# A change to a kernel

A Trainium2 kernel in raw Bass. Each change is traced through the code before it is run; then its result is given, and at the end why.

## The inputs

The reference program's inputs, by name, type and shape:

~~~text
x: float32 [64, 64, 16, 16]
L0_conv_gamma1: float32 [64]
L0_conv_beta1: float32 [64]
L0_conv_w1: float32 [64, 64, 3, 3]
L0_conv_gamma2: float32 [64]
L0_conv_beta2: float32 [64]
L0_conv_w2: float32 [64, 64, 3, 3]
L0_conv_pat: int32 [3, 3]
L0_ffn_router_w: float32 [8, 64]
L0_ffn_w1: float32 [8, 682, 64]
L0_ffn_w2: float32 [8, 64, 682]
L0_ffn_w3: float32 [8, 682, 64]
~~~

## The kernel

This version passes the check below. Parts that the changes do not touch are left out, as marked.

~~~python
from contextlib import ExitStack
import concourse.bass as bass
from concourse import mybir
ALU = mybir.AluOpType
ACT = mybir.ActivationFunctionType
AX = mybir.AxisListType
F32 = mybir.dt.float32
F32R = mybir.dt.float32r
BF16 = mybir.dt.bfloat16
I32 = mybir.dt.int32
ROUND = 1.5 * 2.0 ** 23
LEVELS = 15.0
NOT_CHOSEN = -1e30
def conv_moe_kernel(nc, x, gamma1, beta1, w1, gamma2, beta2, w2, pat, router_w, ew1, ew2, ew3, out):
    N, C, H, W = x.shape
    E, HID, _ = ew1.shape
    HW = H * W
    HALF = N // 2
    S = 512
    IMG = S // HW
    NS = HALF * HW // S
    G = S // 128
    GH = 2 * G
    NP = NS // 2
    GP = 2 * GH
    TOK = N * HW
    TAPS = 9
    ROW = C + 2
    T = 512
    TH = T // 2
    REG = TOK + T
# ... lines 32 to 47 stand in the diff
    xv = x.rearrange("(h p i) c a b -> h p c i (a b)", h=2, i=2 * IMG)
    outv = out.rearrange("(h p i) c a b -> h p c i (a b)", h=2, i=2 * IMG)
    xs = nc.dram_tensor("expert_rows", [E * REG + TH, ROW], F32).ap()
    yout = nc.dram_tensor("result_rows", [2 * TOK, C], F32).ap()
    wsc = nc.dram_tensor("expert_w13", [E * 128, WST], F32).ap()
    w2sc = nc.dram_tensor("expert_w2", [E * 128, KT * C], F32).ap()
    with ExitStack() as ctx:
        def sb(name, shape, dt=F32):
# ... lines 56 to 62 stand in the diff
        half_col = sb("half_col", [128, 2])
        fold = sb("fold", [128, C])
        before = sb("before", [128, 128], BF16)
        ident_bf = sb("ident_bf", [128, 128], BF16)
        ones_bf = sb("ones_bf", [128, 128], BF16)
        centre = sb("centre_half", [128, 128])
        first_pref = sb("first_pref", [128, GP, E])
# ... lines 70 to 76 stand in the diff
        xb = sb("x_all", [128, NS * S])
        yb = sb("y_and_rows", [128, NS * GH * ROW])
        rows_all = yb[:, :].rearrange("p (s g r) -> p s g r", s=NS, g=GH)
        cb = sb("conv1_all", [128, NS * S])
# ... lines 81 to 97 left out
        sq = sb("squares", [128, 2, S])
# ... lines 99 to 114 left out
        mm = sb("route_pref", [128, GP])
# ... lines 116 to 118 left out
        base = sb("base", [128, E])
# ... lines 120 to 123 left out
        tm = sb("tile_map_work", [128, 8, LV, E])
        run = sb("tile_map_sums", [128, 2, 2 * LV * E])
        th = sb("half_map_work", [128, 6, E])
        tcol = sb("tile_map_col", [128, 5])
# ... lines 128 to 143 stand in the diff
            n = 1
            for d in shape:
                n *= d
            v = cb[:, free[0]:free[0] + n]
            free[0] += n
            assert free[0] <= NS * S
            if len(shape) == 1:
                return v
            names = "abc"[:len(shape)]
# ... lines 153 to 167 stand in the diff
        gb_in = sem("gamma_beta_in")
        const_p = sem("const_pool")
# ... lines 170 to 179 left out
        y_rdy = sem("y_ready")
        x_res = sem("x_plus_y_done")
# ... lines 182 to 195 left out
        aff_rdy = sem("affine_ready")
# ... lines 197 to 216 left out
        w_in = sem("w13_in")
        w2_in = sem("w2_in")
        wt_ps = sem("w_turned")
        wt_sb = sem("w_stacked")
        w_out = sem("w_out")
        ex_rdy = sem("exp_ready")
        ex_go = sem("exp_go")
        dummy_out = sem("dummy_out")
# ... lines 225 to 239 stand in the diff
        y_sb = sem("y_copied")
        ro_rdy = sem("rows_out_ready")
        yr_sb = sem("y_rows_ready")
        y_out = [sem(f"y_scatter{v}") for v in range(4)]
# ... lines 244 to 252 left out
        def wait_apart(eng, sem_, value):
            eng.wait_ge(sem_, value)
            eng.sem_inc(passed, 1)
        def stripe(t, s):
            return t[:, bass.ds(s * S, S)]
# ... lines 258 to 278 left out
        def tiles(eng, tile):
            for v in range(4):
                tile(v, v, (0, 0, 0), first=v == 0)
            with eng.Fori(1, NF // 4 - 1) as four:
                for v in range(4):
                    tile(4 * four + v, v, (0, 0, 0))
            tile(NF - 4, 0, (0, 0, 0))
            tile(NF - 3, 1, (0, 0, 0))
            tile(NF - 2, 2, (0, 0, 1))
            tile(NF - 1, 3, (0, 1, 1))
            with eng.Fori(NF // 4, NT // 4 - 1) as four:
                for v in range(4):
                    tile(4 * four + v, v, (1, 1, 1))
            tile(NT - 4, 0, (1, 1, 1))
            tile(NT - 3, 1, (1, 1, 1))
            tile(NT - 2, 2, (1, 1, 1), last=2)
# ... lines 295 to 302 stand in the diff
        wmt_ps, wma_ps = bank[5][0:2, 0:C], bank[5][0:C, C:C + 2]
        sqs = [sq[:, :, :], cb[:, 0:2 * S].rearrange("p (u n) -> p u n", u=2)]
        rT_ps, lg_ps, pos_ps = bank[2:4], bank[4][:, 0:GP * E], bank[5][:, 0:(GP + 1) * E]
        fin_ps = [bank[0:2], bank[2:4]]
# ... lines 307 to 311 left out
        def _(sp):
            for p in range(NP):
                if p >= 2:
                    sp.wait_ge(x_in[p % 2], 32 * (p // 2))
# ... lines 316 to 318 left out
                if p == 1:
                    for k, w in enumerate((w1, w2)):
                        sp.dma_start(wc[:, k, :], w.rearrange("o i a b -> o (i a b)")).then_inc(small_in, 16)
                    sp.dma_start(pati[:], pat.rearrange("a b -> (a b)").partition_broadcast(C)).then_inc(small_in, 16)
                    sp.dma_start(rw[:], router_w).then_inc(small_in, 16)
# ... lines 324 to 327 left out
            sp.wait_ge(const_v, 1)
            sp.dma_start(xs[DUMMY:DUMMY + TH, :].rearrange("(p g) c -> p g c", g=2),
                         pad_rows[:]).then_inc(dummy_out, 16)
            def weights_in(e):
                for k, w in enumerate((ew1, ew3)):
                    we = w.rearrange("e h c -> e (h c)")
# ... lines 334 to 347 stand in the diff
            with sp.Fori(0, E - 1) as e:
                sp.wait_ge(wt_ps, 3 * e + 2)
                weights_in(e + 1)
                sp.wait_ge(wt_sb, 3 * e + 3)
                weights2_in(e + 1)
                weights_out(e)
            sp.wait_ge(wt_sb, 3 * E)
# ... lines 355 to 361 stand in the diff
            def load_rows(j, u, two=0):
                sp.wait_ge(split_rdy, j + 1)
                n = T >> two
                for i in range(1 + two):
                    at = tmap[0:1, two, bass.ds(2 * j - 2 * NF + i if two else j, 1)]
                    src = sp.value_load(at, min_val=0, max_val=DUMMY if two else DUMMY - T)
                    sp.dma_start(xrow[u][:, 2 * i:2 * i + n // 128, :],
                                 xs[bass.ds(src, n), :].rearrange("(p g) c -> p g c", g=n // 128)
                                 ).then_inc(xr_in[i][u], 16)
            def load_weights(j, u, two=0, first=False):
                for i in range(1 + two):
# ... lines 373 to 408 stand in the diff
                for k in range(2):
                    sp.dma_start(yk[k][p].rearrange("q (i n) -> q i n", i=2),
                                 yout[p * 4 * S + k * TOK:(p + 1) * 4 * S + k * TOK, :]
                                 .rearrange("(i q g) c -> q i (g c)", i=2, g=GH)).then_inc(yk_in[p], 16)
            for p in range(NP):
                sp.wait_ge(o_rdy, 2 * p + 6)
# ... lines 415 to 417 left out
            sp.wait_ge(o_out, 32 * NP)
        @block.gpsimd
        def _(pool):
# ... lines 421 to 425 left out
            made(nc.gpsimd.affine_select(out=ident[:], in_=ident[:], compare_op=ALU.not_equal, fill=1.0,
                                         base=0, pattern=[[-1, 128]], channel_multiplier=1))
            made(nc.gpsimd.tensor_copy(ident_bf[:], ident[:]))
            made(nc.gpsimd.memset(before[:], 1.0))
            made(nc.gpsimd.affine_select(out=before[:], in_=before[:], compare_op=ALU.is_gt, fill=0.0,
                                         base=0, pattern=[[1, 128]], channel_multiplier=-1))
            iota = lambda t, pattern, base, cm: made(nc.gpsimd.iota(t, pattern=pattern, base=base,
                   channel_multiplier=cm, allow_small_or_imprecise_dtypes=True))
            iota(first_pref[:], [[0, GP], [-1, E]], E, 0)
# ... lines 435 to 441 stand in the diff
            for t in (chosen, rwt, wblk, *qpad):
                ins = nc.gpsimd.memset(t[:], 0.0)
# ... lines 444 to 456 stand in the diff
                if i % (2 * GH) == 0:
# ... lines 458 to 460 left out
                nc.gpsimd.indirect_dma_start(
                    xs, bass.IndirectOffsetOnAxis(ap=slot_all[:, s, k * GH + g:k * GH + g + 1], axis=0),
# ... lines 463 to 494 stand in the diff
                y = yk[1][p].rearrange("p (g c) -> p g c", g=GP)
                nc.gpsimd.tensor_tensor(y, y, gate_of(1, p), ALU.mult).then_inc(g2_rdy, 1)
        @block.scalar
        def _(act):
            act.sem_inc(c1_rdy, 2)
            act.sem_inc(x1_kept, 2)
            act.sem_inc(y_sb, 1)
            act.wait_ge(small_in, 16 * NSMALL)
            nc.scalar.activation(wc[:], wc[:], ACT.Tanh).then_inc(th_rdy, 1)
            def square(p):
                v = p % 2
                for u in range(2):
# ... lines 507 to 511 left out
                    nc.scalar.activation(stripe(yb, s), cen_ps[v][u][:], ACT.Copy).then_inc(y_cen, 1)
# ... lines 513 to 536 left out
            def blocks(k):
# ... lines 538 to 540 left out
                nc.scalar.activation(wblk[64:128, k, :, 64:128], turned[64:128], ACT.Copy).then_inc(wb_rdy, 1)
# ... lines 542 to 552 left out
            def affine(l, s, u):
                act.wait_ge(qp_rdy, s + l * NS + 1)
                nc.scalar.activation(qt[u][:], stripe(cb if l else yb, s), ACT.Relu,
                                     bias=aff[:, l, 1:2], scale=aff[:, l, 0:1]).then_inc(q_rdy, 1)
            def keep_conv1(s, u):
                act.wait_ge(cv_rdy, s + 3)
                nc.scalar.activation(stripe(cb, s), conv_ps[u][:], ACT.Copy).then_inc(c1_rdy, 1)
            act.wait_ge(bva_rdy, 1)
            nc.scalar.activation(bt[:, 0, 1:2], bt[:, 0, 0:1], ACT.Sqrt).then_inc(bsd_rdy, 1)
            act.wait_ge(aff_rdy, 1)
# ... lines 563 to 565 left out
            act.wait_ge(aff_rdy, 2)
            def squares(p):
                for u in range(2):
                    s = 2 * p + u
                    act.wait_ge(x1_rdy, s + 3)
                    nc.scalar.activation(stripe(xb, s), x1[u][:], ACT.Copy).then_inc(x1_kept, 1)
                for u in range(2):
                    act.wait_ge(rT_rdy, 2 * p + u + 1)
                    nc.scalar.activation(sq[:, u, :], rT_ps[u][:], ACT.Square).then_inc(rs_rdy, 1)
            def route(p, first=False, last=0):
                act.wait_ge(rsd_rdy, 2 * p + 1)
                nc.scalar.activation(st[:, 1, :], st[:, 0, :], ACT.Sqrt).then_inc(rsd_rdy, 1)
                if not last:
# ... lines 579 to 595 stand in the diff
                nc.scalar.activation(w2s[0:HR, HT, :], w_bank(2)[0:HR, HT * C:KT * C],
                                     ACT.Copy).then_inc(wt_sb, 1)
                if last != 1:
# ... lines 599 to 604 left out
            nc.scalar.activation(lg[:], lg[:], ACT.Exp).then_inc(ex_rdy, 1)
# ... lines 606 to 626 stand in the diff
                    copy_y(j - 1, 1 - u)
                for k in range(KT):
                    silu(j, k)
                if last != 1:
                    copy_xT(j + 1, 1 - u)
# ... lines 632 to 643 left out
        def _(dve):
            class Chain:
                base = 0
                def begin(self, n=0, per=0):
                    self.at, self.k, self.per = n, 0, per
                    return self
                def __call__(self, ins, *between):
# ... lines 651 to 654 left out
                    dve.wait_ge(self.sem, self.base + self.at * self.per + self.k)
                def end(self):
# ... lines 657 to 666 left out
            dve.sem_inc(mul_rdy, 3)
# ... lines 668 to 689 left out
            V.tensor_reduce(wmax[:], wc[:], AX.X, ALU.max, apply_absolute_value=True).then_inc(wm_rdy, 1)
# ... lines 691 to 696 left out
            V.tensor_copy(wmax_spread[:], wmax_row[:].broadcast_to([2, C])).then_inc(wmr_rdy, 1)
# ... lines 698 to 709 left out
            def spread(p):
# ... lines 711 to 714 left out
                V.tensor_copy(wide[:], st[:, 2, :].unsqueeze(2).broadcast_to([128, GP, C])).then_inc(rstd_rdy, 1)
                c.end()
            def norm(p, u):
# ... lines 718 to 720 left out
                V.tensor_tensor(stripe(yb, s), stripe(yb, s), bc_ps[u][:], ALU.mult).then_inc(y_rdy, 1)
            def stats0(p):
                for u in range(2):
                    s = 2 * p + u
                    dve.wait_ge(y_rdy, s + 2)
                    V.bn_stats(bn[:, 0, s, :], stripe(yb, s)).then_inc(st_rdy, 1)
# ... lines 727 to 740 left out
            dve.wait_ge(st_rdy, NS)
# ... lines 742 to 745 left out
            V.tensor_copy(rwt[64:128, E:2 * E], bank[7][64:128, 0:E]).then_inc(rwt_rdy, 1)
            def batch_norm(l, of):
# ... lines 748 to 767 left out
                V.scalar_tensor_tensor(aff[:, l, 1:2], gb[:, 2 * l + 1:2 * l + 2], LEVELS, t[:, 3:4],
                                       ALU.mult, ALU.subtract).then_inc(aff_rdy, 1)
            q_chain = chain("vector_quant")
            def quant_round(l, s, u):
                dve.wait_ge(q_rdy, s + l * NS + 1)
                V.tensor_scalar(qt[u][:], qt[u][:], LEVELS, ROUND, ALU.min, ALU.add).then_inc(q_chain.sem, 1)
            def quant_pad(l, s, u):
                dve.wait_ge(q_chain.sem, s + l * NS + 1)
                dve.wait_ge(cv_rdy, s + l * NS + 1)
# ... lines 777 to 790 left out
            pipelined(dve, lambda s, u: quantise(0, s, u),
                      lambda s, u: None if isinstance(s, int) and s == 0 else stats1(s - 1, 1 - u), NS)
            stats1(NS - 1, 1)
            batch_norm(1, 1.0 / (LEVELS * LEVELS))
            r_chain = chain("vector_route")
# ... lines 796 to 802 stand in the diff
                                       ALU.mult, ALU.add).then_inc(x1_rdy, 1)
            def of_pair(t, p):
                v = t[:, bass.ds(2 * p, 2)]
# ... lines 806 to 864 left out
            V.memset(mm[:], 0.0).then_inc(ex_go, 1)
# ... lines 866 to 875 stand in the diff
            one(V.tensor_copy(begin[:, 1:LV, :], cum[:, 0:LV - 1, :]))
            one(V.tensor_tensor(tiles_of, cum, begin, ALU.subtract))
            Z = LV * E
# ... lines 879 to 903 left out
            V.tensor_copy(twide[:, 0, :], tcol[:, 2:3].broadcast_to([128, 128])).then_inc(map_rdy, 1)
            dve.wait_ge(mapT_rdy, 1)
            V.tensor_scalar(expert_of[:, 0, :], bank[5][:, 128:256], -1.0, float(E), ALU.mult, ALU.add)
# ... lines 907 to 915 stand in the diff
            less_before(less, nh)
            place(ah, inh, less, nh, first, TH, region[:, 0, :], expert_no[:, 0, :], 1)
            one(V.tensor_scalar(tcol[:, 4:5], tcol[:, 4:5], -float(DUMMY), float(DUMMY), ALU.mult, ALU.add))
            V.tensor_tensor(tcol[:, 1:2], tcol[:, 1:2], tcol[:, 4:5], ALU.add)
            V.tensor_copy(twide[:, 1, :], tcol[:, 3:4].broadcast_to([128, 128])).then_inc(map_rdy, 1)
# ... lines 921 to 923 left out
            V.tensor_scalar(tmap[:, 3, :], bank[5][0:1, 384:512], 128.0, None, ALU.mult).then_inc(tmap_rdy, 1)
            d_chain = chain("vector_split")
            def split(j, u, two=0):
                c = d_chain.begin(j, 1)
                dve.wait_ge(xr_in[0][u], (j - u) * 8 + 16)
                if two:
# ... lines 930 to 936 stand in the diff
                    ins = V.tensor_scalar(second[u][:, n * i:n * i + n], xrow[u][:, n * i:n * i + n, C + 1],
                                          expert_of[:, two, at], float(TOK), ALU.not_equal, ALU.mult)
# ... lines 939 to 977 stand in the diff
            one(V.reciprocal(g0, gsum[:]))
# ... lines 979 to 984 left out
            def add(p):
                for u in range(2):
                    s = 2 * p + u
                    dve.wait_ge(fin_rdy, s + 9)
                    V.tensor_tensor(stripe(xb, s), stripe(xb, s), fin_ps[p % 2][u][:], ALU.add).then_inc(o_rdy, 1)
# ... lines 990 to 997 left out
        def _(pe):
            mm = nc.tensor.matmul
# ... lines 1000 to 1006 left out
            def centred(p):
                for u in range(2):
# ... lines 1009 to 1012 left out
                    mm(cen_ps[p % 2][u][:], centre[:], stripe(xb, s), start=True, stop=True).then_inc(cen_rdy, 1)
# ... lines 1014 to 1020 left out
            def spread(p):
                pe.wait_ge(rstd_rdy, p + 1)
                for u in range(2):
                    if p >= 1:
                        pe.wait_ge(y_rdy, 2 * p + u)
# ... lines 1026 to 1033 left out
            mm(wmt_ps, wmax[:], ident[0:C, 0:C], start=True, stop=True).then_inc(wmt_rdy, 1)
            var(0)
            pe.wait_ge(wmr_rdy, 1)
            mm(wma_ps, wmax_spread[:], ident[0:2, 0:2], start=True, stop=True).then_inc(wma_rdy, 1)
# ... lines 1038 to 1053 left out
            nc.tensor.transpose(bank[7][:, 0:E], rwc[:].rearrange("e d c -> e (d c)"), ident[0:E, 0:E]).then_inc(rT2, 1)
            def pair_up(l):
                pe.wait_ge(agg_rdy, l + 1)
                mm(bank[6][:, 0:2], pair[:], mv2[:, l, :], start=True, stop=True).then_inc(pr_rdy, 1)
            def conv(l, s, u):
                pe.wait_ge(qp_rdy, s + l * NS + 3)
# ... lines 1060 to 1072 left out
            def turn_rows(p):
# ... lines 1074 to 1080 left out
                for u in range(2):
                    for g in range(G):
                        ins = mm(lg_ps[:, 16 * (G * u + g):16 * (G * u + g) + 16], x1[u][:, 128 * g:128 * g + 128],
                                 rwt[:], start=True, stop=True)
                ins.then_inc(lg_rdy, 1)
            def conv_pair(p):
# ... lines 1087 to 1093 stand in the diff
                    ins = nc.tensor.transpose(w_bank(t // 4)[:, 128 * (t % 4):128 * (t % 4) + 128], wr[:, t, :, :].rearrange("p k c -> p (k c)"), ident[:])
# ... lines 1095 to 1102 stand in the diff
                w2v = wr2[:, 0:HT * 128].rearrange("c (p t) -> c t p", t=HT)
                for t in range(HT):
                    nc.tensor.transpose(w_bank(2)[:, C * t:C * t + C], w2v[:, t, :], ident[0:C, 0:C])
                nc.tensor.transpose(w_bank(2)[0:HR, C * HT:C * KT], wr2[:, HT * 128:HID],
                                    ident[0:C, 0:C]).then_inc(wt_ps, 1)
# ... lines 1108 to 1124 left out
            for i in range(2):
                pe.wait_ge(map_rdy, i + 1)
# ... lines 1127 to 1139 stand in the diff
                if k == 0:
                    pe.wait_ge(wt_in[0][u], (j - u) * 16 + 32)
                    if two:
                        pe.wait_ge(wt_in[1][u], (j - NF - u) * 16 + 32)
# ... lines 1144 to 1180 stand in the diff
                u = v % 2
                for k in range(KT):
                    up(j, u, k, two[0])
# ... lines 1184 to 1195 stand in the diff
                for u in range(2):
                    for g in range(G):
                        ins = nc.tensor.transpose(fin_ps[p % 2][u][:, 128 * g:128 * g + 128],
                                                  yk[0][p][:, S * u + 128 * g:S * u + 128 * g + 128], ident[:])
# ... lines 1200 to 1202 left out
def kernel(**inputs):
# ... lines 1204 to 1209 left out
    for name in _INS:
        a = np.ascontiguousarray(inputs[name])
        arrays[f"in_{name}"] = a
        args.append(nc.dram_tensor(f"in_{name}", a.shape, mb.dt.from_np(a.dtype), kind="ExternalInput").ap())
    shape = inputs['x'].shape
    args.append(nc.dram_tensor("out_0", shape, mb.dt.from_np(np.dtype("float32")), kind="ExternalOutput").ap())
# ... lines 1216 to 1218 left out
~~~

## The check

Each version is built for the chip and then run in the instruction-level simulator with its race detector on. The run must end, and the outputs must be finite and agree with the reference within bounds. A version can fail by a data race, a semaphore race, a deadlock, NaN or inf, wrong values, a read of memory that it has not written, or a refusal by the build. The simulator fills memory that was never written with NaN and refuses most reads of bytes that still belong to an earlier tile. The race detector takes semaphore waits and drains, with what follows from them, as order. Queue order serves between TensorE's matmuls and transposes, except in the row-tile case below; on another engine it does not order a compute instruction's write after an earlier compute instruction's read, whatever the distance. It also counts as data races, when nothing orders them, two engines on one PSUM bank and 32-partition quadrant, reads included; two matmuls from different row tiles of one tiling mode into one bank and quadrant; and two Pool instructions in which different Q7 cores both read or both write the same 16 partitions, the cores being counted from each operand's start partition. A wait on an engine's compute instruction covers its earlier compute instructions. Most reads of SBUF or PSUM bytes last written under another tensor's name are refused, padding included.

## Change 1, to the kernel above

~~~diff
--- before.py
+++ after.py
@@ -32,16 +32,16 @@
     DUMMY = E * REG
     SNAPS = tuple(range(4, NS + 1))
     FULL = [(2 * TOK * n // NS - E * (T - 1)) // T // 4 * 4 for n in SNAPS]
-    ROWS_AHEAD, ROWS_PER_TILE = 100, 3.2
+    ROWS_AHEAD, ROWS_PER_TILE = 110, 4.0
+    RING = 12
     NF = FULL[-1]
     NH = ((2 * TOK - NF * T) // TH + E - 1 + 1) // 2 * 2
     NT = NF + NH // 2
-    NPAD = E * (TH // 128)
     HT = HID // 128
     HR = HID - HT * 128
     KT = HT + 1
-    WST = KT * 128
     TAIL = HT * 128
+    WST = 2 * TAIL + 128
     TAIL3 = 64
     LV = len(SNAPS)
     assert NS == 16 and C == 64 and E == 8 and KT == 6 and HR <= 64 and NT % 4 == 0
@@ -56,7 +56,8 @@
             return ctx.enter_context(nc.sbuf_tensor(name, shape, dt))
         def sem(name):
             return ctx.enter_context(nc.semaphore(name))
-        bank = [ctx.enter_context(nc.psum_tensor(f"bank{i}", [128, 512], F32)) for i in range(8)]
+        banks = [ctx.enter_context(nc.psum_tensor(f"banks{i}", [128, 2, 512], F32)) for i in range(4)]
+        bank = [banks[i // 2][:, i % 2, :] for i in range(8)]
         ident = sb("ident", [128, 128])
         same_half = sb("same_half", [128, 128])
         pair = sb("pair", [128, 128])
@@ -70,7 +71,6 @@
         expert_no = sb("expert_no", [128, LV, E])
         region = sb("region", [128, LV, E])
         tile_no = sb("tile_no", [128, 1])
-        pad_off = sb("pad_off", [128, TH // 128, E])
         token0 = sb("token0", [128, GP])
         pad_rows = sb("pad_rows", [128, 2, ROW])
         silu_first = sb("silu_first", [128, 1])
@@ -128,16 +128,14 @@
         twide = sb("tile_map_wide", [128, 2, 128])
         expert_of = sb("tile_expert", [128, 2, 128])
         tmap = sb("tile_map", [1, 4, 128], I32)
-        padf = sb("pad_slot_f", [128, TH // 128, E])
-        padi = sb("pad_slot", [128, TH // 128, E], I32)
+        ends = sb("region_ends", [1, E], I32)
         wr = sb("w13_rows", [128, HT, 2, C])
-        wt = sb("w13_tail", [HR, 3, C])
+        wt = sb("w13_tail", [HR, 2, C])
         wr2 = sb("w2_rows", [C, HID])
-        wstk = sb("w13_stacked", [128, WST])
+        wstk = sb("w13_stacked", [128, TAIL + 128])
         w2s = sb("w2_stacked", [128, KT, C])
-        wbuf = [[sb(f"w13_{u}", [128, WST])[:, :] for u in range(2)]]
+        wbuf = [sb(f"w13_{u}", [128, WST]) for u in range(2)]
         w2buf = [[sb(f"w2_{u}", [128, KT, C])[:, :, :] for u in range(2)]]
-        wbuf.append([sb("w13_second", [128, WST])[:, :], wstk[:, :]])
         w2buf.append([yb[:, u * KT * C:(u + 1) * KT * C].rearrange("p (k c) -> p k c", k=KT) for u in range(2)])
         free = [0]
         def carve(*shape):
@@ -153,15 +151,14 @@
             return v.rearrange(f"p ({' '.join(names)}) -> p {' '.join(names)}",
                                **{names[i]: shape[i] for i in range(1, len(shape))})
         xrow = [carve(4, ROW) for u in range(2)]
-        hl = [carve(4, 2, C) for u in range(2)]
+        xpair = [carve(2, 2, C) for u in range(2)]
         sbuf = [carve(T) for u in range(3)]
         hbuf = [carve(T) for k in range(HT)] + [wide[:].rearrange("p g c -> p (g c)")[:, 0:T]]
         second = [carve(4) for u in range(2)]
-        ysb = [carve(T) for u in range(2)]
-        yrow = [carve(4, C) for v in range(4)]
+        ysb = [sb(f"y_turned{u}", [128, TH]) for u in range(2)]
+        yrow = [carve(4, C) for r in range(RING - 1)] + [sq[:, 0, 0:4 * C].rearrange("p (g c) -> p g c", g=4)]
         dest_all = sb("dest_all", [128, NT, 4], I32)
-        destc = [sb(f"dest_now{v}", [128, 4], I32) for v in range(4)]
-        xT = [sb(f"xT_{u}", [128, T]) for u in range(2)]
+        xT = [sb(f"xT_{u}", [128, TH]) for u in range(2)]
         yk = [[t[:, p * GP * C:(p + 1) * GP * C] for p in range(NP)] for t in (yb, cb)]
         x_in = [sem(f"x_in{u}") for u in range(2)]
         small_in = sem("small_in")
@@ -225,15 +222,15 @@
         map_rdy = sem("map_cols_ready")
         mapT_rdy = sem("map_turned")
         tmap_rdy = sem("tile_map_ready")
-        padi_rdy = sem("pad_slots_ready")
+        ends_rdy = sem("region_ends_ready")
         pad_out = sem("pad_out")
         xr_in = [[sem(f"{n}_rows_in{u}") for u in range(2)] for n in ("tile", "second")]
         wt_in = [[sem(f"{n}_w_in{u}") for u in range(2)] for n in ("tile", "second")]
         split_rdy = sem("split_ready")
         xt_rdy = sem("xT_ready")
         xt_sb = sem("xT_copied")
-        h1_rdy = sem("h1_ready")
-        h3_rdy = sem("h3_ready")
+        ha_rdy = sem("hidden_a_ready")
+        hb_rdy = sem("hidden_b_ready")
         silu_rdy = sem("silu_ready")
         mul_rdy = sem("hidden_ready")
         w2_rdy = sem("w2_done")
@@ -295,8 +292,8 @@
             tile(NT - 1, 3, (1, 1, 1), last=1)
         conv_ps = [bank[0], bank[1]]
         w_bf = [bank[6 + k][:, 128:512].bitcast(BF16)[:, 0:TAPS * C] for k in range(2)]
-        h1_ps, h3_ps, y_ps = bank[0:3], bank[3:6], bank[6]
-        turn_ps = bank[7]
+        h_ps = banks[0:3]
+        y_ps, out_ps, turn_ps = bank[6][:, 0:TH], bank[6][:, TH:T], bank[7][:, 0:TH]
         def w_bank(b):
             return bank[6 + b % 2]
         cen_ps, bc_ps, var_ps = [bank[0:2], bank[2:4]], bank[4:6], bank[6:8]
@@ -334,14 +331,17 @@
                     sp.dma_start(wr[:, :, k, :],
                                  we[bass.ds(e, 1), 0:HT * 128 * C].rearrange("a (p t c) -> (a p) t c", p=128, t=HT)
                                  ).then_inc(w_in, 16)
-                    for i in ((0, 2), (1,))[k]:
-                        sp.dma_start(wt[:, i, :],
-                                     we[bass.ds(e, 1), HT * 128 * C:HID * C].rearrange("a (p n) -> (a p) n", p=HR)
-                                     ).then_inc(w_in, 16)
+                    sp.dma_start(wt[:, k, :],
+                                 we[bass.ds(e, 1), HT * 128 * C:HID * C].rearrange("a (p n) -> (a p) n", p=HR)
+                                 ).then_inc(w_in, 16)
             def weights2_in(e):
                 sp.dma_start(wr2[:], ew2[bass.ds(e, 1), :, :].rearrange("a c h -> (a c) h")).then_inc(w2_in, 16)
             def weights_out(e):
-                sp.dma_start(wsc[bass.ds(e * 128, 128), :], wstk[:]).then_inc(w_out, 16)
+                for h in range(2):
+                    to = wsc[bass.ds(e * 128 + C * h, C), :]
+                    sp.dma_start(to[:, 0:TAIL], wstk[0:C, 0:TAIL]).then_inc(w_out, 16)
+                    sp.dma_start(to[:, TAIL:2 * TAIL], wstk[C:2 * C, 0:TAIL]).then_inc(w_out, 16)
+                    sp.dma_start(to[:, 2 * TAIL:WST], wstk[0:C, TAIL:TAIL + 128]).then_inc(w_out, 16)
                 sp.dma_start(w2sc[bass.ds(e * 128, 128), :], w2s[:].rearrange("p k c -> p (k c)")).then_inc(w_out, 16)
             weights_in(0)
             weights2_in(0)
@@ -355,7 +355,7 @@
             weights_out(E - 1)
             sp.wait_ge(dummy_out, 16)
             sp.wait_ge(tmap_rdy, 1)
-            sp.wait_ge(w_out, 32 * E)
+            sp.wait_ge(w_out, 112 * E)
             def scattered(stripes):
                 for u in range(2):
                     sp.wait_ge(scat[u], 16 * 2 * GH * ((stripes + 1 - u) // 2))
@@ -373,36 +373,39 @@
                     at = tmap[0:1, 2 + two, bass.ds(2 * j - 2 * NF + i if two else j, 1)]
                     exp = sp.value_load(at, min_val=0, max_val=(E - 1) * 128)
                     if not first and i == 0:
-                        sp.wait_ge(h1_rdy, KT * j - KT)
-                        sp.wait_ge(h3_rdy, KT * j - KT)
-                    sp.dma_start(wbuf[i][u], wsc[bass.ds(exp, 128), :]).then_inc(wt_in[i][u], 16)
+                        sp.wait_ge(ha_rdy, KT * j - KT)
+                        sp.wait_ge(hb_rdy, KT * j - KT)
+                    if two:
+                        sp.dma_start(wbuf[u][C * i:C * i + C, :], wsc[bass.ds(exp + C * i, C), :]).then_inc(wt_in[i][u], 16)
+                    else:
+                        sp.dma_start(wbuf[u][:], wsc[bass.ds(exp, 128), :]).then_inc(wt_in[0][u], 16)
                     if not first and i == 0:
                         sp.wait_ge(w2_rdy, KT // 2 * j - KT // 2 + 2)
                     sp.dma_start(w2buf[i][u].rearrange("p k c -> p (k c)"), w2sc[bass.ds(exp, 128), :]
                                  ).then_inc(wt_in[i][u], 16)
+            def pad(e):
+                end = sp.value_load(ends[0:1, e:e + 1], min_val=0, max_val=DUMMY - TH)
+                sp.dma_start(xs[bass.ds(end, TH), :].rearrange("(p g) c -> p g c", g=2), pad_rows[:]).then_inc(pad_out, 16)
             scattered(SNAPS[0])
             for u in range(2):
                 load_rows(u, u)
                 load_weights(u, u, first=True)
-            for u in range(2):
-                load_rows(2 + u, u)
-            for j in range(2, NF - 2):
+            for j in range(2, NF):
+                if j in FULL:
+                    scattered(SNAPS[FULL.index(j) + 1])
+                load_rows(j, j % 2)
                 load_weights(j, j % 2)
-                if j + 2 in FULL:
-                    scattered(SNAPS[FULL.index(j + 2) + 1])
-                load_rows(j + 2, j % 2)
+                if j == 2:
+                    sp.wait_ge(ends_rdy, 1)
+                if j - 2 < E:
+                    pad(j - 2)
             sp.wait_ge(tmap_rdy, 2)
-            sp.wait_ge(pad_out, 16 * NPAD)
-            for u in range(2):
-                load_weights(NF - 2 + u, u)
-                load_rows(NF + u, u, two=1)
-            with sp.Fori(NF // 2, NT // 2 - 1) as pair_:
+            sp.wait_ge(pad_out, 16 * E)
+            with sp.Fori(NF // 2, NT // 2) as pair_:
                 j = 2 * pair_
                 for u in range(2):
+                    load_rows(j + u, u, two=1)
                     load_weights(j + u, u, two=1)
-                    load_rows(j + u + 2, u, two=1)
-            for u in range(2):
-                load_weights(NT - 2 + u, u, two=1)
             for v in range(4):
                 sp.wait_ge(y_out[v], 64 * (NT // 4))
             for p in range(NP):
@@ -435,7 +438,6 @@
             iota(expert_no[:], [[0, LV], [1, E]], 0, 0)
             iota(region[:], [[0, LV], [1, E]], 0, 0)
             iota(tile_no[:], [[0, 1]], 0, 1)
-            iota(pad_off[:], [[128, TH // 128], [0, E]], 0, 1)
             iota(token0[:], [[2 * S, 2], [1, GH]], 0, GH)
             made(nc.gpsimd.memset(ones_bf[:], 1.0))
             pool.sem_inc(const_p, 1)
@@ -444,13 +446,17 @@
             ins.then_inc(zero_p, 1)
             pool.wait_ge(small_in, 16 * NSMALL)
             made(nc.gpsimd.tensor_copy(patf[:], pati[:]))
+            def residual(s):
+                pool.wait_ge(y_rdy, s + 2)
+                nc.gpsimd.dma_start(stripe(xb, s), stripe(yb, s), accum_op=ALU.add).then_inc(x_res, 16)
+            for s in range(4):
+                residual(s)
             pool.wait_ge(wq_rdy, 4)
             wv = wc[:].rearrange("o k (i t) -> o (k i) t", t=TAPS)
             nc.gpsimd.tensor_tensor(wv, wv, patf[:].unsqueeze(1).broadcast_to([C, 2 * C, TAPS]),
                                     ALU.mult).then_inc(wmask_rdy, 1)
-            pool.wait_ge(aff_rdy, 1)
-            with pool.Fori(0, NS) as s:
-                nc.gpsimd.tensor_tensor(stripe(xb, s), stripe(xb, s), stripe(yb, s), ALU.add).then_inc(x_res, 1)
+            for s in range(4, NS):
+                residual(s)
             def scatter_row(i):
                 s, k, g = i // (2 * GH), i % (2 * GH) // GH, i % GH
                 u = s % 2
@@ -463,32 +469,21 @@
                     rows_all[:, s, g, :], None).then_inc(scat[u], 16)
             def scatter_y(j, v):
                 wait_apart(pool, yr_sb, j + 3)
+                if j >= 4:
+                    wait_apart(pool, y_out[v], 64 * (j // 4))
                 for g in range(4):
                     nc.gpsimd.indirect_dma_start(
-                        yout, bass.IndirectOffsetOnAxis(ap=destc[v][:, g:g + 1], axis=0),
-                        yrow[v][:, g, :], None, bounds_check=2 * TOK - 1, oob_is_err=False
+                        yout, bass.IndirectOffsetOnAxis(ap=dest_all[:, j, g:g + 1], axis=0),
+                        yrow[j % RING][:, g, :], None, bounds_check=2 * TOK - 1, oob_is_err=False
                     ).then_inc(y_out[v], 16)
-            def scatter_pad(i):
-                if i == 0:
-                    wait_apart(pool, padi_rdy, 1)
-                nc.gpsimd.indirect_dma_start(
-                    xs, bass.IndirectOffsetOnAxis(ap=padi_flat[:, i:i + 1], axis=0),
-                    pad_rows[:, 0, :], None).then_inc(pad_out, 16)
-            padi_flat = padi[:].rearrange("p i e -> p (i e)")
-            done, padded = 0, 0
-            for j in range(NF - 2):
+            done = 0
+            for j in range(NT):
                 upto = min(int(ROWS_AHEAD + ROWS_PER_TILE * j), 2 * GH * NS)
                 while done < upto:
                     scatter_row(done)
                     done += 1
-                for _ in range(4 if done == 2 * GH * NS else 0):
-                    if padded < NPAD:
-                        scatter_pad(padded)
-                        padded += 1
                 scatter_y(j, j % 4)
-            assert done == 2 * GH * NS and padded == NPAD
-            for j in range(NF - 2, NT):
-                scatter_y(j, j % 4)
+            assert done == 2 * GH * NS
             pool.wait_ge(gate_rdy, 1)
             for p in range(NP):
                 pool.wait_ge(yk_in[p], 32)
@@ -579,17 +574,14 @@
                     for u in range(2):
                         affine(1, 2 * p + 4 + u, u)
                 if not first:
-                    wait_apart(act, w_out, 32 * p)
+                    wait_apart(act, w_out, 112 * p)
                 act.wait_ge(wt_ps, 3 * p + 1)
                 nc.scalar.activation(wstk[:, 0:512], w_bank(0)[:], ACT.Copy).then_inc(wt_sb, 1)
                 act.wait_ge(wt_ps, 3 * p + 2)
                 nc.scalar.activation(wstk[:, 512:TAIL], w_bank(1)[:, 0:128], ACT.Copy)
-                for r, i in ((slice(0, C), 0), (slice(C, 2 * C), 1)):
-                    nc.scalar.activation(wstk[r, TAIL:TAIL + HR], w_bank(1)[r, 128 + 128 * i:128 + 128 * i + HR],
-                                         ACT.Copy)
-                    ins = nc.scalar.activation(wstk[r, TAIL + TAIL3:TAIL + TAIL3 + HR],
-                                               w_bank(1)[r, 256 - 128 * i:256 - 128 * i + HR], ACT.Copy)
-                ins.then_inc(wt_sb, 1)
+                nc.scalar.activation(wstk[0:C, TAIL:TAIL + 128].rearrange("p (k n) -> p k n", k=2)[:, :, 0:HR],
+                                     w_bank(1)[0:C, 128:128 + 2 * TAIL3].rearrange("p (k n) -> p k n", k=2)[:, :, 0:HR],
+                                     ACT.Copy).then_inc(wt_sb, 1)
                 act.wait_ge(wt_ps, 3 * p + 3)
                 nc.scalar.activation(w2s[:, 0:HT, :].rearrange("p k c -> p (k c)"), w_bank(2)[:, 0:HT * C],
                                      ACT.Copy)
@@ -606,21 +598,18 @@
             nc.scalar.activation(top2[:], top2[:], ACT.Exp).then_inc(ex_rdy, 1)
             nc.scalar.activation(silu_first[:], half_col[:, 0:1], ACT.Silu)
             def silu(j, k):
-                act.wait_ge(h1_rdy, KT * j + k + 1)
-                if k < HT:
-                    nc.scalar.activation(sbuf[k % 3][:], h1_ps[k % 3][:], ACT.Silu).then_inc(silu_rdy, 1)
-                else:
-                    nc.scalar.activation(sbuf[k % 3][0:HR, 0:TH], h1_ps[k % 3][0:HR, 0:TH], ACT.Silu)
-                    act.wait_ge(h3_rdy, KT * j + k + 1)
-                    nc.scalar.activation(sbuf[k % 3][0:HR, TH:T], h3_ps[k % 3][0:HR, TH:T],
-                                         ACT.Silu).then_inc(silu_rdy, 1)
+                m = 128 if k < HT else HR
+                act.wait_ge(ha_rdy, KT * j + k + 1)
+                act.wait_ge(hb_rdy, KT * j + k + 1)
+                nc.scalar.activation(sbuf[k % 3][0:m, :].rearrange("p (i n) -> p i n", i=2), h_ps[k % 3][0:m, :, 0:TH],
+                                     ACT.Silu).then_inc(silu_rdy, 1)
             def copy_xT(j, u):
                 act.wait_ge(xt_rdy, j + 1)
-                nc.scalar.activation(xT[u][:], turn_ps[:], ACT.Copy).then_inc(xt_sb, 1)
+                nc.scalar.activation(xT[u][:], turn_ps, ACT.Copy).then_inc(xt_sb, 1)
             def copy_y(j, u):
                 act.wait_ge(w2_rdy, KT // 2 * j + KT // 2 + 2)
                 act.wait_ge(ro_rdy, j + 1)
-                nc.scalar.activation(ysb[u], y_ps[:], ACT.Copy).then_inc(y_sb, 1)
+                nc.scalar.activation(ysb[u][:], y_ps, ACT.Copy).then_inc(y_sb, 1)
             def tile(j, v, two, first=False, last=0):
                 u = v % 2
                 if not first:
@@ -796,7 +785,7 @@
             def add_conv(p, u):
                 s = 2 * p + u
                 dve.wait_ge(cv_rdy, s + NS + 3)
-                dve.wait_ge(x_res, NS)
+                dve.wait_ge(x_res, 16 * NS)
                 dve.wait_ge(x1_kept, s + 1)
                 dve.wait_ge(lg_rdy, p + 1)
                 V.scalar_tensor_tensor(x1[u][:], conv_ps[u][:], 1.0 / (LEVELS * LEVELS), stripe(xb, s),
@@ -866,10 +855,8 @@
             tiles_of, begin, cnt, a, in_, tmp = (tm[:, k] for k in range(6))
             flat = lambda v: v.rearrange("p l e -> p (l e)")
             cum = tm[:, 6]
-            for n in range(TH // 128):
-                V.tensor_tensor(padf[:, n, :], pad_off[:, n, :], base[:], ALU.add)
             one(V.tensor_tensor(cnt, counts, region[:], ALU.subtract))
-            V.tensor_copy(padi[:], padf[:]).then_inc(padi_rdy, 1)
+            V.tensor_copy(ends[:], base[0:1, :]).then_inc(ends_rdy, 1)
             one(V.tensor_scalar(tmp, cnt, -(T / 2 - 0.5), 1.0 / T, ALU.add, ALU.mult))
             one(V.tensor_scalar(cum, tmp, ROUND, -ROUND, ALU.add, ALU.add))
             V.memset(begin[:, 0, :], 0.0)
@@ -907,9 +894,10 @@
             V.tensor_copy(tmap[:, 0, :], bank[5][0:1, 0:128])
             V.tensor_scalar(tmap[:, 2, :], bank[5][0:1, 128:256], 128.0, None, ALU.mult).then_inc(tmap_rdy, 1)
             rest, first, nh, ah, inh, less = (th[:, k] for k in range(6))
-            one(V.tensor_scalar(first, tmp[:, LV - 1, :], float(NF), 0.0, ALU.add, ALU.max))
-            one(V.tensor_tensor(first, first, tiles_of[:, LV - 1, :], ALU.min))
-            one(V.scalar_tensor_tensor(first, first, float(T), begin[:, LV - 1, :], ALU.mult, ALU.add))
+            one(V.tensor_scalar(a, tmp, float(NF), 0.0, ALU.add, ALU.max))
+            one(V.tensor_tensor(a, a, tiles_of, ALU.min))
+            one(V.tensor_reduce(first, a.rearrange("p l e -> p e l"), AX.X, ALU.add))
+            one(V.tensor_scalar(first, first, float(T), None, ALU.mult))
             one(V.tensor_tensor(rest, cnt[:, LV - 1, :], first, ALU.subtract))
             one(V.tensor_scalar(nh, rest, TH / 2 - 0.5, 1.0 / TH, ALU.add, ALU.mult))
             one(V.tensor_scalar(nh, nh, ROUND, -ROUND, ALU.add, ALU.add))
@@ -930,7 +918,6 @@
                     dve.wait_ge(xr_in[1][u], (j - NF - u) * 8 + 16)
                 if not isinstance(j, int) or j >= 2:
                     dve.wait_ge(xt_rdy, j - 1)
-                xr = xrow[u][:, :, 0:C]
                 n = 4 >> two
                 for i in range(1 + two):
                     at = bass.ds(2 * j - 2 * NF + i if two else j, 1)
@@ -939,39 +926,41 @@
                 c(ins)
                 V.tensor_tensor(dest_all[:, bass.ds(j, 1), :].rearrange("p a g -> p (a g)"), second[u][:],
                                 xrow[u][:, :, C], ALU.add)
-                V.tensor_copy(hl[u], xr.unsqueeze(2).broadcast_to([128, 4, 2, C])).then_inc(split_rdy, 1)
+                V.tensor_copy(xpair[u], xrow[u][:, :, 0:C].rearrange("p (h q) c -> p q h c", h=2)).then_inc(split_rdy, 1)
                 c.end()
             def hidden(j, u, k):
                 n = KT * j + k
                 dve.wait_ge(silu_rdy, n + 1)
-                dve.wait_ge(h3_rdy, n + 1)
                 dve.wait_ge(w2_rdy, KT // 2 * j + k // 2)
-                if k < HT:
-                    V.tensor_tensor(hbuf[k], sbuf[k % 3], h3_ps[k % 3][:], ALU.mult).then_inc(mul_rdy, 1)
-                else:
-                    V.tensor_tensor(hbuf[k][0:HR, 0:TH], sbuf[k % 3][0:HR, 0:TH],
-                                    h1_ps[k % 3][TAIL3:TAIL3 + HR, 0:TH], ALU.mult)
-                    V.tensor_tensor(hbuf[k][0:HR, TH:T], sbuf[k % 3][0:HR, TH:T],
-                                    h3_ps[k % 3][TAIL3:TAIL3 + HR, TH:T], ALU.mult).then_inc(mul_rdy, 1)
-            def rows_out(j, v):
+                m = 128 if k < HT else HR
+                h3 = h_ps[k % 3][:, :, TH:T] if k < HT else h_ps[k % 3][TAIL3:TAIL3 + HR, :, 0:TH]
+                by_half = lambda t: t[0:m, :].rearrange("p (i n) -> p i n", i=2)
+                V.tensor_tensor(by_half(hbuf[k]), by_half(sbuf[k % 3]), h3, ALU.mult).then_inc(mul_rdy, 1)
+            def rows_out(j, v, r):
                 dve.wait_ge(ro_rdy, j + 3)
-                if not isinstance(j, int) or j >= 4:
-                    dve.wait_ge(y_out[v], (j - v) * 16)
-                V.tensor_reduce(yrow[v], turn_ps[:].rearrange("p (g h c) -> p g c h", g=4, h=2), AX.X, ALU.add)
-                V.tensor_copy(destc[v][:], dest_all[:, bass.ds(j, 1), :].rearrange("p a g -> p (a g)")
-                              ).then_inc(yr_sb, 1)
-            def tile(j, v, two, first=False, last=0):
-                u = v % 2
+                if not isinstance(j, int) or j >= RING:
+                    dve.wait_ge(y_out[v], 16 * (j - v - RING + 4))
+                V.tensor_copy(yrow[r].rearrange("p (h q) c -> p q h c", h=2),
+                              out_ps.rearrange("p (q h c) -> p q h c", q=2, h=2)).then_inc(yr_sb, 1)
+            def tile(j, r, prev=True):
+                u = r % 2
                 for k in range(KT):
                     hidden(j, u, k)
-                    if k == 1 and not first:
-                        rows_out(j - 1, (v - 1) % 4)
-                if not last:
-                    split(j + 2, u, two[2])
+                    if k == 1 and prev:
+                        rows_out(j - 1, (r - 1) % 4, (r - 1) % RING)
+                if not isinstance(j, int) or j + 2 < NT:
+                    split(j + 2, u, 1 if isinstance(j, int) and j + 2 >= NF else 0)
             split(0, 0)
             split(1, 1)
-            tiles(dve, tile)
-            rows_out(NT - 1, 3)
+            for j in range(RING + 1):
+                tile(j, j % RING, prev=j > 0)
+            turns = (NF - 2 - RING - 1) // RING
+            with dve.Fori(1, turns + 1) as turn:
+                for r in range(RING):
+                    tile(RING * turn + r + 1, (r + 1) % RING)
+            for j in range(RING * (turns + 1) + 1, NT):
+                tile(j, j % RING)
+            rows_out(NT - 1, 3, (NT - 1) % RING)
             g0, g1 = gate[:, 0], gate[:, 1]
             dve.wait_ge(ex_rdy, 2)
             one(V.tensor_reduce(gsum[:], lg[:], AX.X, ALU.add))
@@ -1087,7 +1076,7 @@
                 for u in range(2):
                     conv(1, 2 * p + u, u)
             def stack_weights(p):
-                pe.wait_ge(w_in, 80 * p + 80)
+                pe.wait_ge(w_in, 64 * p + 64)
                 if not isinstance(p, int) or p >= 1:
                     pe.wait_ge(wt_sb, 3 * p)
                 for t in range(HT):
@@ -1095,8 +1084,8 @@
                     if t == 3:
                         ins.then_inc(wt_ps, 1)
                 for i in range(2):
-                    ins = nc.tensor.transpose(w_bank(1)[:, 128 + 128 * i:128 + 128 * i + HR],
-                                              wt[:, i:i + 2, :].rearrange("p k c -> p (k c)"), ident[0:HR, 0:HR])
+                    ins = nc.tensor.transpose(w_bank(1)[0:C, 128 + TAIL3 * i:128 + TAIL3 * i + HR], wt[:, i, :],
+                                              ident[0:HR, 0:HR])
                 ins.then_inc(wt_ps, 1)
                 pe.wait_ge(w2_in, 16 * p + 16)
                 wait_apart(pe, wt_sb, 3 * p + 1)
@@ -1127,13 +1116,12 @@
                 mm(bank[5][0:1, 256 * i:256 * i + 128], tcol[:, i:i + 1], ident[:], start=True, stop=True)
                 mm(bank[5][:, 256 * i + 128:256 * i + 256], twide[:, i, :], ident[:], start=True, stop=True
                    ).then_inc(mapT_rdy, 1)
-            def turn(j, u, first=False):
+            def turn(j, u):
                 pe.wait_ge(split_rdy, j + 3)
-                if not first:
-                    pe.wait_ge(yr_sb, j + 1)
-                for g in range(4):
-                    ins = nc.tensor.transpose(turn_ps[:, 128 * g:128 * g + 128],
-                                              hl[u][:, g, :, :].rearrange("p d c -> p (d c)"), ident[:])
+                if not isinstance(j, int) or j >= 1:
+                    pe.wait_ge(xt_sb, j)
+                for q in range(2):
+                    ins = nc.tensor.transpose(turn_ps[:, 128 * q:128 * q + 128], xpair[u][:, q, :, :].rearrange("p h c -> p (h c)"), ident[:])
                 ins.then_inc(xt_rdy, 1)
             def up(j, u, k, two=0):
                 n = KT * j + k
@@ -1144,37 +1132,33 @@
                     pe.wait_ge(xt_sb, j + 1)
                 pe.wait_ge(mul_rdy, n + 1)
                 if k == HT:
-                    for i, (ps, rdy) in enumerate(((h1_ps, h1_rdy), (h3_ps, h3_rdy))):
-                        rows_, r = slice(TH * i, TH * i + TH), slice(C * i, C * i + C)
-                        mm(ps[k % 3][:, rows_], wbuf[i * two][u][r, TAIL:TAIL + 128], xT[u][r, rows_],
+                    for i, rdy in enumerate((ha_rdy, hb_rdy)):
+                        r = slice(C * i, C * i + C)
+                        mm(h_ps[k % 3][:, i, 0:TH], wbuf[u][r, 2 * TAIL:WST], xT[u][r, :],
                            start=True, stop=True).then_inc(rdy, 1)
                     return
-                for i in range(1 + two):
-                    rows_ = slice(TH * i, TH * i + (T >> two))
-                    for ps, h, rdy in ((h1_ps, 0, h1_rdy), (h3_ps, C, h3_rdy)):
-                        ins = mm(ps[k % 3][:, rows_], wbuf[i][u][h:h + C, 128 * k:128 * k + 128], xT[u][h:h + C, rows_],
-                                 start=True, stop=True)
-                        if i == two:
-                            ins.then_inc(rdy, 1)
+                w, xa, xb_ = wbuf[u], xT[u][0:C, :], xT[u][C:2 * C, :]
+                b1, b3 = slice(128 * k, 128 * k + 128), slice(TAIL + 128 * k, TAIL + 128 * k + 128)
+                for i, b in enumerate((b1, b3)):
+                    a_ = mm(h_ps[k % 3][:, 0, TH * i:TH * i + TH], w[0:C, b], xa, start=True, stop=True)
+                    b_ = mm(h_ps[k % 3][:, 1, TH * i:TH * i + TH], w[C:2 * C, b], xb_, start=True, stop=True)
+                a_.then_inc(ha_rdy, 1)
+                b_.then_inc(hb_rdy, 1)
             def down(j, u, k, two=0):
                 if k == 0:
                     pe.wait_ge(y_sb, j + 1)
+                    pe.wait_ge(yr_sb, j + 2)
                 wait_apart(pe, mul_rdy, KT * j + k + 5)
-                for e in range(1 + two):
-                    rows_ = slice(TH * e, TH * e + (T >> two))
-                    for i in range(k, k + 2):
-                        h = 64 * (i % 2)
-                        ins = mm(y_ps[h:h + 64, rows_], w2buf[e][u][:, i, :], hbuf[i][:, rows_],
-                                 start=i < 2 and e == 0, stop=i >= KT - 2 and e == two)
+                for i in range(k, k + 2):
+                    for h in range(2):
+                        ins = mm(y_ps[C * h:C * h + C, :], w2buf[h * two][u][:, i, :], hbuf[i][:, TH * h:TH * h + TH],
+                                 start=i == 0, stop=i == KT - 1)
                 ins.then_inc(w2_rdy, 1)
-            def rows_out(j, u, last=False):
+            def rows_out(j, u):
                 pe.wait_ge(y_sb, j + 2)
-                if not last:
-                    pe.wait_ge(xt_sb, j + 2)
-                else:
-                    pe.wait_ge(yr_sb, j + 2)
-                for g in range(4):
-                    ins = nc.tensor.transpose(turn_ps[:, 128 * g:128 * g + 128], ysb[u][:, 128 * g:128 * g + 128],
+                pe.wait_ge(yr_sb, j + 2)
+                for q in range(2):
+                    ins = nc.tensor.transpose(out_ps[:, 128 * q:128 * q + 128], ysb[u][:, 128 * q:128 * q + 128],
                                               ident[:])
                 ins.then_inc(ro_rdy, 1)
             def tile(j, v, two, first=False, last=0):
@@ -1184,12 +1168,12 @@
                     if k == 2 and not first:
                         rows_out(j - 1, 1 - u)
                 if last != 1:
-                    turn(j + 1, 1 - u, first)
+                    turn(j + 1, 1 - u)
                 for k in range(0, KT, 2):
                     down(j, u, k, two[0])
-            turn(0, 0, True)
+            turn(0, 0)
             tiles(pe, tile)
-            rows_out(NT - 1, 1, True)
+            rows_out(NT - 1, 1)
             for p in range(NP):
                 pe.wait_ge(g1_rdy, p + 1)
                 pe.wait_ge(o_rdy, 2 * p + 2)
~~~

### Trace

1. The hunks in order.
- Constants: Pool pacing 110 + 4.0j, RING=12, WST=2·TAIL+128.
- PSUM: `banks[4]` of [128,2,512], with `bank[i]` as views.
- SBUF: `ends` replaces the pad tables; `wt`, `wbuf`, `xpair`, `ysb`, `yrow`, `xT` are resized or moved; `destc` goes.
- Semaphores: `ha_rdy`/`hb_rdy` and `ends_rdy` are new.
- SP: weights in/out, totals 64 and 112, halved loads for double tiles, `pad(e)`, rows now loaded just before weights.
- Pool: the residual becomes an accumulating DMA; scatter uses `dest_all` and 12 row buffers.
- ACT: tail copy, silu, copies. DVE: `ends`, `first`, split, hidden, rows_out, loop by 12. PE: stack_weights, turn, up, down, rows_out.

2. Constants. NS=16 gives TOK=16384, FULL = 4n−8 = 8,12,…,56, NF=56, NH=(16+8)//2·2=24, NT=68. GH=8, so there are 256 row scatters. WST=1408 and TAIL=640.

3. Carve space. xrow 528, xpair 512, sbuf 1536, hbuf 5·512=2560, second 8, yrow 11·256=2816: 7960 ≤ 8192, so the assert holds. Named SBUF grows by about 2·640−768 columns for wbuf, with ysb's added 512 cancelling xT's loss. That is small, and the total cannot be formed.

4. Weights. `weights_in` makes 4 DMAs = 64, matching `w_in, 64 * p + 64`. `weights_out` makes 3·2+1 = 7 = 112, matching `112 * p` and `112 * E`. The transpose leaves w1 in rows 0:64 and w3 in 64:128; the three DMAs per h put w1, w3 and both tails side by side in both row halves. Tail columns HR..63 of `wstk` must have been initialised; the earlier full store had the same gaps, and the initialising line is left out. Tail transposes give [64,HR] at columns 128 and 192 of bank 7, which the ACT copy reads. `wt_ps` and `wt_sb` still rise by 3 per expert.

5. Row layout. xpair[p,q,h,c] = xrow[p,2h+q,c]. `turn` gives xT[64h+c,128q+p], so half h holds g=2h,2h+1. For a double tile, i=0 loads g 0,1 and i=1 loads g 2,3, while wbuf rows 64i hold expert i. This matches `w2buf[h * two]`, and the output `(h q) c -> p q h c` restores g.

6. PSUM in `up`. Do two row tiles meet in a bank? Rows 0:64 write `h_ps[..][:, 0, ..]` and rows 64:128 write `[:, 1, ..]`: separate banks. The tail also writes bank i only. h1 and h3 share a bank on disjoint columns, each start and stop, so nothing accumulates across them. Silu waits both `ha_rdy` and `hb_rdy`, whose increments sit on the last matmul of each half; DVE waits `silu_rdy`; PE reuses the banks after `mul_rdy n+1`, initial 3, hence after product k−3. ACT and DVE never share them at once.

7. Bank 6 now holds both `y_ps` and `out_ps`. With yr_sb starting at 2 and y_sb at 1, down(j) waits y_sb j+1 (copy_y(j−1)) and yr_sb j+2 (DVE rows_out(j−1)). PE rows_out(j) waits y_sb j+2, that is copy_y(j), and the previous DVE read. copy_y(j) waits for down(j), itself after DVE rows_out(j−1). Each pair is ordered. Could a transpose clear accumulation bits mid-group? rows_out(j−1) is issued in `up`, before down(j)'s first matmul. In down, h=0 and h=1 start separately, on quadrants 0-1 and 2-3; the Trainium skill's PSUM page says clearing covers the bank times the written quadrants, so neither clears the other.

8. Bank 7: turn(j) waits xt_sb j, which is copy_xT(j−1). `xpair` reuse in split(j) waits xt_rdy j−1, which is turn(j−2). Both close.

9. DVE loop. The prologue runs j=0..12. turns=(56−15)//12=3, so the loop runs j=13..48, then 49..67. j=13 gives r=1; j=24 gives r=0; j=48 gives r=0. Dynamic splits reach 50 < NF, so two=0 is right. split(56) comes from static j=54 with two=1. The parity of r is that of j.

10. Ring. rows_out(12) waits y_out[0] ≥ 16·(12−0−12+4)=64, scatter_y(0). rows_out(67) waits 16·(67−3−8)=896=64·14, the 14 v=3 tiles through 55, and uses slot 7. Pool waits `64 * (j // 4)` before adding four to that semaphore, so in-flight tiles never mix increments. `dest_all[:, j]` is never rewritten. Slot 11 is `sq[:,0]`, always under its own name, whose square readers all come before the tile phase.

11. Pacing. SP at load j in FULL needs 4j+48 scatters: 80 at j=8, 256 at j=52. Pool has issued 110+4j before scatter_y(j), and 256 at j=37. Does SP wait in a cycle? load_weights(j) needs tiles through j−2: ha_rdy 6j−6, and w2_rdy 3j−1 with initial 2. split(j) in DVE tile j−2 needs only load_rows(j), which follows load_weights(j−1) and thus tiles through j−3. It does not close a cycle.

12. Pads. `ends` is copied from base on partition 0 after a chained wait, and SP waits `ends_rdy` at j=2. Pads run at j=2..9, eight of them, and `16 * E` is awaited before the first half-tile read. Rows end..end+255 lie past every scattered row and inside REG=TOK+512; full tiles read only real rows. A scheduled overlap is not visible.

13. `first` now sums clamped full tiles over all levels. `a` is free after the first map; tmp's last write is left out, but its last level already carried the same meaning. The reduce of `p e l` gives [128,E], matching.

14. Residual. The DMA into xb[s] waits y_rdy s+2, initial 1, so norm(s) is done. PE's read of xb[s] precedes centred y, hence y_rdy. DVE waits the complete 256 before reading xb, and rows overwrite yb only after x1. The GpSimd queue is the one on which the Trainium skill's DMA page allows accumulation; stripes are disjoint, so its warning about another write to the same bytes does not apply.

15. Does Pool's early wait on y_rdy for s=0..3 block `wmask_rdy` in a cycle? That needs a PE, ACT or DVE wait on the masked weights ahead of norm(1,1). Those stream positions are left out; the printed PE spread waits show none.

16. No printed line yields a fault. The riskiest new access is bank 6 shared by `y_ps` and `out_ps`, closed by `pe.wait_ge(yr_sb, j + 2)` together with the y_sb waits. Residual doubt lies with the early residual wait and unseen initialisations. The forecast is a pass.

Verdict before the run: it passes the check (chance of passing: 74 in 100).

### Result

The version passed the check. It also gave the right result on a Trainium2 chip.

## Why change 1 passed

A near version failed with a data race:

~~~text
PsumBankConflict: PSUM bank conflict (core 0): PE WRITE(bank3) and the earlier PE WRITE(bank3) both use PSUM bank 3, partitions 0-31, and nothing orders them: the earlier instruction is PE instruction #831 and engine PE is only synchronized with PE instructions through #829. PSUM collision: two Tensor Engine matmuls from different row tiles (stationary operands at SBUF partitions 64 and 0, tiling mode 64x128) write the same PSUM bank quadrant (partitions 0-127 and 0-127) without ordering. The PE array runs different row tiles of one tiling mode concurrently; on trn2 this is NRT error 1004 (PSUM_COLLISION) at 4 or more fp32 columns per matmul and silently wrong sums at 1-2 columns.
[cut]
~~~

From that version to this one (the hunks that bear on the fault; 2 others are left out):

~~~diff
--- before.py
+++ after.py
@@ -57,5 +57,6 @@
         def sem(name):
             return ctx.enter_context(nc.semaphore(name))
-        bank = [ctx.enter_context(nc.psum_tensor(f"bank{i}", [128, 512], F32)) for i in range(8)]
+        banks = [ctx.enter_context(nc.psum_tensor(f"banks{i}", [128, 2, 512], F32)) for i in range(4)]
+        bank = [banks[i // 2][:, i % 2, :] for i in range(8)]
         ident = sb("ident", [128, 128])
         same_half = sb("same_half", [128, 128])
@@ -229,6 +230,6 @@
         xt_rdy = sem("xT_ready")
         xt_sb = sem("xT_copied")
-        h1_rdy = sem("h1_ready")
-        h3_rdy = sem("h3_ready")
+        ha_rdy = sem("hidden_a_ready")
+        hb_rdy = sem("hidden_b_ready")
         silu_rdy = sem("silu_ready")
         mul_rdy = sem("hidden_ready")
@@ -292,5 +293,5 @@
         conv_ps = [bank[0], bank[1]]
         w_bf = [bank[6 + k][:, 128:512].bitcast(BF16)[:, 0:TAPS * C] for k in range(2)]
-        h1_ps, h3_ps = bank[0:3], bank[3:6]
+        h_ps = banks[0:3]
         y_ps, out_ps, turn_ps = bank[6][:, 0:TH], bank[6][:, TH:T], bank[7][:, 0:TH]
         def w_bank(b):
@@ -598,12 +599,9 @@
             nc.scalar.activation(silu_first[:], half_col[:, 0:1], ACT.Silu)
             def silu(j, k):
-                act.wait_ge(h1_rdy, KT * j + k + 1)
-                if k < HT:
-                    nc.scalar.activation(sbuf[k % 3][:], h1_ps[k % 3][:], ACT.Silu).then_inc(silu_rdy, 1)
-                else:
-                    nc.scalar.activation(sbuf[k % 3][0:HR, 0:TH], h1_ps[k % 3][0:HR, 0:TH], ACT.Silu)
-                    act.wait_ge(h3_rdy, KT * j + k + 1)
-                    nc.scalar.activation(sbuf[k % 3][0:HR, TH:T], h3_ps[k % 3][0:HR, TH:T],
-                                         ACT.Silu).then_inc(silu_rdy, 1)
+                m = 128 if k < HT else HR
+                act.wait_ge(ha_rdy, KT * j + k + 1)
+                act.wait_ge(hb_rdy, KT * j + k + 1)
+                nc.scalar.activation(sbuf[k % 3][0:m, :].rearrange("p (i n) -> p i n", i=2), h_ps[k % 3][0:m, :, 0:TH],
+                                     ACT.Silu).then_inc(silu_rdy, 1)
             def copy_xT(j, u):
                 act.wait_ge(xt_rdy, j + 1)
@@ -933,13 +932,9 @@
                 n = KT * j + k
                 dve.wait_ge(silu_rdy, n + 1)
-                dve.wait_ge(h3_rdy, n + 1)
                 dve.wait_ge(w2_rdy, KT // 2 * j + k // 2)
-                if k < HT:
-                    V.tensor_tensor(hbuf[k], sbuf[k % 3], h3_ps[k % 3][:], ALU.mult).then_inc(mul_rdy, 1)
-                else:
-                    V.tensor_tensor(hbuf[k][0:HR, 0:TH], sbuf[k % 3][0:HR, 0:TH],
-                                    h1_ps[k % 3][TAIL3:TAIL3 + HR, 0:TH], ALU.mult)
-                    V.tensor_tensor(hbuf[k][0:HR, TH:T], sbuf[k % 3][0:HR, TH:T],
-                                    h3_ps[k % 3][TAIL3:TAIL3 + HR, TH:T], ALU.mult).then_inc(mul_rdy, 1)
+                m = 128 if k < HT else HR
+                h3 = h_ps[k % 3][:, :, TH:T] if k < HT else h_ps[k % 3][TAIL3:TAIL3 + HR, :, 0:TH]
+                by_half = lambda t: t[0:m, :].rearrange("p (i n) -> p i n", i=2)
+                V.tensor_tensor(by_half(hbuf[k]), by_half(sbuf[k % 3]), h3, ALU.mult).then_inc(mul_rdy, 1)
             def rows_out(j, v, r):
                 dve.wait_ge(ro_rdy, j + 3)
@@ -1138,15 +1133,16 @@
                 pe.wait_ge(mul_rdy, n + 1)
                 if k == HT:
-                    for i, (ps, rdy) in enumerate(((h1_ps, h1_rdy), (h3_ps, h3_rdy))):
-                        rows_, r = slice(TH * i, TH * i + TH), slice(C * i, C * i + C)
-                        mm(ps[k % 3][:, rows_], wbuf[u][r, 2 * TAIL:WST], xT[u][r, :],
+                    for i, rdy in enumerate((ha_rdy, hb_rdy)):
+                        r = slice(C * i, C * i + C)
+                        mm(h_ps[k % 3][:, i, 0:TH], wbuf[u][r, 2 * TAIL:WST], xT[u][r, :],
                            start=True, stop=True).then_inc(rdy, 1)
                     return
                 w, xa, xb_ = wbuf[u], xT[u][0:C, :], xT[u][C:2 * C, :]
                 b1, b3 = slice(128 * k, 128 * k + 128), slice(TAIL + 128 * k, TAIL + 128 * k + 128)
-                mm(h1_ps[k % 3][:, 0:TH], w[0:C, b1], xa, start=True, stop=True)
-                mm(h3_ps[k % 3][:, TH:T], w[C:2 * C, b3], xb_, start=True, stop=True)
-                mm(h3_ps[k % 3][:, 0:TH], w[0:C, b3], xa, start=True, stop=True).then_inc(h3_rdy, 1)
-                mm(h1_ps[k % 3][:, TH:T], w[C:2 * C, b1], xb_, start=True, stop=True).then_inc(h1_rdy, 1)
+                for i, b in enumerate((b1, b3)):
+                    a_ = mm(h_ps[k % 3][:, 0, TH * i:TH * i + TH], w[0:C, b], xa, start=True, stop=True)
+                    b_ = mm(h_ps[k % 3][:, 1, TH * i:TH * i + TH], w[C:2 * C, b], xb_, start=True, stop=True)
+                a_.then_inc(ha_rdy, 1)
+                b_.then_inc(hb_rdy, 1)
             def down(j, u, k, two=0):
                 if k == 0:
~~~

The easiest place to break is `up`. Each hidden block before the tail takes four matmuls (the tail takes one from each row tile): two with the stationary at partitions 0 to 63 (`w[0:C, b]`) and two at 64 to 127 (`w[C:2 * C, b]`). These are two row tiles, which the PE array may run at once. The TensorE exception in the check, the PSUM page and the message all say that queue order does not protect two such writes to one bank and quadrant.

In this version the bank follows the row tile. `h_ps[k % 3][:, 0, ...]` takes only `w[0:C, ...]`, and `h_ps[k % 3][:, 1, ...]` only `w[C:2 * C, ...]`, the tail included through `h_ps[k % 3][:, i, 0:TH]`. `h_ps = banks[0:3]` makes these the even and odd banks of 0 to 5.

The near version placed by product. `h3_ps[k % 3][:, TH:T]` was written from `w[C:2 * C, b3]`, and next `h3_ps[k % 3][:, 0:TH]` from `w[0:C, b3]`. At k % 3 = 0 both are bank 3, which matches "stationary operands at SBUF partitions 64 and 0". They are likely the pair, since the message gives #831 but no source line. Disjoint columns do not help.

Silu and the product now read both banks of a pair. Silu waits on `ha_rdy` and `hb_rdy`, the product on `silu_rdy`, and PE reuse on `mul_rdy`.

The trace in hindsight. The forecast was right, and step 6 decided it: it asked the row-tile question and closed it on "separate banks".

Step 11 is false in "needs only load_rows(j)". `split` also has `dve.wait_ge(xt_rdy, j - 1)`, which is turn(j−2), issued in PE tile j−3. The wait closes no cycle. The other counts come out again: 7960 columns carved, NT=68, and 896 for the last ring wait.

Step 16 ranked bank 6 as the riskiest access; the near run failed in the hidden banks that step 6 covered.

The pass settles, for the inputs run, the doubts over the early residual wait and the unseen initialisations. Steps 4, 10, 14 and 15 rested partly on left-out lines; step 13's reading of `tmp` was a guess.

To carry over. When matmuls with stationary operands at partitions 0 and 64 write PSUM, list row tile against bank and quadrant for every one, tail included; disjoint columns and queue order do not separate two row tiles of one tiling mode in one bank and quadrant.
